# Reordering the start of the first GNN layer: degree trees, first-tile work and the interleave of aggregations, degree sums and weight products across VectorE, ScalarE and TensorE

A Trainium2 kernel in raw Bass, reviewed for correctness before it was run.

## The reference

~~~python
import numpy as np
import jax
import jax.numpy as jnp
def _softmax(x, axis=-1):
    return jax.nn.softmax(x, axis=axis)
def _gelu(x):
    return jax.nn.gelu(x, approximate=True)
def _silu(x):
    return jax.nn.silu(x)
def _sigmoid(x):
    return jax.nn.sigmoid(x)
def _layernorm(x, axis=-1, eps=1e-05):
    m = jnp.mean(x, axis=axis, keepdims=True)
    v = jnp.var(x, axis=axis, keepdims=True)
    return (x - m) / jnp.sqrt(v + eps)
def _scatter_add(tgt, idx, src, axis=0):
    return tgt.at[idx].add(src)
def _segment_sum(src, seg, n):
    return jax.ops.segment_sum(src, seg, n)
kernel_name = 'mk_gnn_resnorm_d2_gnn_r32_d7d7f8'
def setup_inputs(seed: int=0):
    np.random.seed(seed)
    _w = jnp.asarray
    def _rec_inputs():
        import jax
        import jax.numpy as jnp
        _gk = jax.random.key(seed)
        x = -0.0002117 + 1 * jax.random.normal(jax.random.fold_in(_gk, 1), (3125, 256), jnp.float32)
        src = jax.random.randint(jax.random.fold_in(_gk, 2), (50000,), 0, 3125, jnp.int32)
        dst = jax.random.randint(jax.random.fold_in(_gk, 3), (50000,), 0, 3125, jnp.int32)
        _o = jnp.argsort(dst, stable=True)
        src = src[_o]
        dst = dst[_o]
        return (x, src, dst)
    x, src, dst = _rec_inputs()
    def _L0_gnn_setup():
        import jax, jax.numpy as jnp
        import numpy as np
        N = 3125
        E = 100000
        IN_DIM = 256
        def _edge_vals(rows):
            deg = jnp.zeros((N,), dtype=jnp.float32).at[rows].add(1.0)
            deg = jnp.where(deg == 0, 1.0, deg)
            return 1.0 / deg[rows]
        def _layer(x, rows, cols, vals, W, b):
            neigh = jax.ops.segment_sum(vals[:, None] * x[cols], rows, num_segments=N)
            cat = jnp.concatenate([x, neigh], axis=1)
            return jax.nn.relu(cat @ W.T + b)
        key = jax.random.key(seed)
        k1, k2, k3, k4, k5 = jax.random.split(key, 5)
        features = jax.random.normal(k1, (N, IN_DIM), dtype=jnp.float32)
        rows = jax.random.randint(k2, (E,), 0, N, dtype=jnp.int64)
        cols = jax.random.randint(k3, (E,), 0, N, dtype=jnp.int64)
        s0 = 1.0 / np.sqrt(2 * IN_DIM)
        W0 = jax.random.normal(k4, (256, 2 * IN_DIM), dtype=jnp.float32) * s0
        b0 = jnp.zeros((256,), dtype=jnp.float32)
        s1 = 1.0 / np.sqrt(2 * 256)
        W1 = jax.random.normal(k5, (256, 2 * 256), dtype=jnp.float32) * s1
        b1 = jnp.zeros((256,), dtype=jnp.float32)
        return {'features': features, 'rows': rows, 'cols': cols, 'W0': W0, 'b0': b0, 'W1': W1, 'b1': b1}
    _L0_gnn_all = _L0_gnn_setup()
    _L0_gnn_in = {k: v for k, v in _L0_gnn_all.items() if k in ('W0', 'b0', 'W1', 'b1')}
    del _L0_gnn_all
    def _L1_gnn_setup():
        import jax, jax.numpy as jnp
        import numpy as np
        N = 3125
        E = 50000
        IN_FEATS = 256
        OUT_FEATS = 256
        MAXK = 32
        def _maxk(x, k):
            _, idx = jax.lax.top_k(x, k)
            rows = jnp.arange(x.shape[0])[:, None]
            mask = jnp.zeros_like(x).at[rows, idx].set(1.0)
            return x * mask
        key = jax.random.key(seed)
        k1, k2, k3, k4, k5 = jax.random.split(key, 5)
        feat = jax.random.normal(k1, (N, IN_FEATS), dtype=jnp.float32)
        W_self = jax.random.normal(k2, (IN_FEATS, OUT_FEATS), dtype=jnp.float32) * (1.0 / np.sqrt(IN_FEATS))
        W_neigh = jax.random.normal(k3, (IN_FEATS, OUT_FEATS), dtype=jnp.float32) * (1.0 / np.sqrt(IN_FEATS))
        src = jax.random.randint(k4, (E,), 0, N, dtype=jnp.int64)
        dst = jax.random.randint(k5, (E,), 0, N, dtype=jnp.int64)
        return {'feat': feat, 'W_self': W_self, 'W_neigh': W_neigh, 'src': src, 'dst': dst}
    _L1_gnn_all = _L1_gnn_setup()
    _L1_gnn_in = {k: v for k, v in _L1_gnn_all.items() if k in ('W_self', 'W_neigh')}
    del _L1_gnn_all
    return {'x': x, 'src': src, 'dst': dst, 'L0_gnn_W0': _L0_gnn_in['W0'], 'L0_gnn_b0': _L0_gnn_in['b0'], 'L0_gnn_W1': _L0_gnn_in['W1'], 'L0_gnn_b1': _L0_gnn_in['b1'], 'L1_gnn_W_self': _L1_gnn_in['W_self'], 'L1_gnn_W_neigh': _L1_gnn_in['W_neigh']}
def reference(x, src, dst, L0_gnn_W0, L0_gnn_b0, L0_gnn_W1, L0_gnn_b1, L1_gnn_W_self, L1_gnn_W_neigh):
    import jax
    import jax.numpy as jnp
    def _L0_gnn_ref(features, rows, cols, W0, b0, W1, b1):
        import jax, jax.numpy as jnp
        import numpy as np
        N = 3125
        E = 100000
        IN_DIM = 256
        def _edge_vals(rows):
            deg = jnp.zeros((N,), dtype=jnp.float32).at[rows].add(1.0)
            deg = jnp.where(deg == 0, 1.0, deg)
            return 1.0 / deg[rows]
        def _layer(x, rows, cols, vals, W, b):
            neigh = jax.ops.segment_sum(vals[:, None] * x[cols], rows, num_segments=N)
            cat = jnp.concatenate([x, neigh], axis=1)
            return jax.nn.relu(cat @ W.T + b)
        vals = _edge_vals(rows)
        x = _layer(features, rows, cols, vals, W0, b0)
        x = _layer(x, rows, cols, vals, W1, b1)
        return x
    def _L1_gnn_ref(feat, W_self, W_neigh, src, dst):
        import jax, jax.numpy as jnp
        import numpy as np
        N = 3125
        E = 50000
        IN_FEATS = 256
        OUT_FEATS = 256
        MAXK = 32
        def _maxk(x, k):
            _, idx = jax.lax.top_k(x, k)
            rows = jnp.arange(x.shape[0])[:, None]
            mask = jnp.zeros_like(x).at[rows, idx].set(1.0)
            return x * mask
        n = feat.shape[0]
        h_self = feat @ W_self
        h_neigh = feat @ W_neigh
        h_sparse = _maxk(h_neigh, MAXK)
        msg = h_sparse[src]
        summed = jax.ops.segment_sum(msg, dst, num_segments=n)
        deg = jax.ops.segment_sum(jnp.ones((src.shape[0],), dtype=feat.dtype), dst, num_segments=n)
        neigh = summed / jnp.maximum(deg, 1.0)[:, None]
        return h_self + neigh
    x = _layernorm(x + _L0_gnn_ref(x, src, dst, L0_gnn_W0, L0_gnn_b0, L0_gnn_W1, L0_gnn_b1), axis=-1)
    x = _layernorm(x + _L1_gnn_ref(x, L1_gnn_W_self, L1_gnn_W_neigh, src, dst), axis=-1)
    return x
_drawn_inputs = setup_inputs
def setup_inputs(seed=0):
    import zlib
    import numpy as np
    out = dict(_drawn_inputs(seed))
    spreads = {'L0_gnn_b0': (0.0, 0.1), 'L0_gnn_b1': (0.0, 0.1)}
    factors = {}
    for name, (base, spread) in spreads.items():
        noise = np.random.default_rng([zlib.crc32(name.encode()), seed]).standard_normal(out[name].shape)
        drawn = base * np.exp(spread * noise) if base else spread * noise
        out[name] = jnp.asarray(drawn.astype(out[name].dtype))
    for name, factor in factors.items():
        out[name] = (out[name] * factor).astype(out[name].dtype)
    return out
~~~

## The kernel before

This version passed the check below.

Parts that the change does not touch are left out, as marked.

~~~python
from contextlib import ExitStack
import concourse.bass as bass
from concourse import mybir
N, E, F = 3125, 50000, 256
P = 125
NT = N // P
CH = E // P
PARTS = ((0, 112), (112, P))
BOTH = 16 * len(PARTS)
SLAB = N + 3
G = 4
W = 25
WT = P // W
NW = N // W
QW = 5
QKEY = NT * QW
QN = N // QW
QJ = 2
QS = P
SETS = [(0, 7), (7, 13), (13, 19), (19, 25)]
FILLS = len(SETS)
EW = 5 * P
EWP = EW + 3
XC = [0, 7, 13, 19, 25]
PICKS = [(0, 125), (125, QN)]
OWN = {1: [0], 2: [1], 3: [2, 3]}
OWN.update((_t, [_t]) for _t in range(4, NT))
PACK = 128
KEEP = 4
KEY = NT * W
B0W = 13
EQ, EG = 4, CH // 4
YS = 2.0 ** 10
NSC = 8
NST = 16
PC = P + 1
REG = NT * PC
HELD = 8
CR = 6
ZG = 5
MAXK = 32
TINY = 2.0 ** -16
EPS = 1e-5
NEG = -3.0e38
ROUND = 12582912.0
TG = [4, 8, 5, 8]
TG0 = [0, 4, 12, 17]
DG = [(0, 9), (9, 17), (17, 25)]
F32, F16, I32, U16 = mybir.dt.float32, mybir.dt.float16, mybir.dt.int32, mybir.dt.uint16
ALU = mybir.AluOpType
ACT = mybir.ActivationFunctionType
X = mybir.AxisListType.X
ds = bass.ds
def gnn(nc, x, src, dst, w0, b0, w1, b1, wself, wneigh, out):
    ctx = ExitStack()
    with ctx:
        sem_names = set()
        def sem(name):
            assert name not in sem_names
            sem_names.add(name)
            return ctx.enter_context(nc.semaphore(name))
# ... lines 62 to 197 left out
        c_dram = nc.dram_tensor("c_dram", (NT, P, N), F16).ap()
        wparts_dram = nc.dram_tensor("wparts_dram", (2, 128, 8 * F), F16).ap()
        own_dram = nc.dram_tensor("own_dram", (NT, P, F), F32).ap()
        own1_dram = nc.dram_tensor("own1_dram", (NT, P, F), F32).ap()
        z_dram = nc.dram_tensor("z_dram", (NT, P, F), F32).ap()
        x_t = x.rearrange("(t p) f -> t p f", p=P)
        out_t = out.rearrange("(t p) f -> t p f", p=P)
        pair = [ctx.enter_context(nc.psum_tensor(f"pair{i}", [128, 8, 128], F32)) for i in range(2)]
        both = [t[:, :, :].rearrange("p (b w) c -> p b (w c)", b=2) for t in pair]
        bank = [pair[i // 2][:, 4 * (i % 2):4 * (i % 2) + 4, :].rearrange("p w c -> p (w c)") for i in range(4)]
        bank += [ctx.enter_context(nc.psum_tensor(f"bank{i}", [128, 512], F32)) for i in range(4, 8)]
# ... lines 209 to 268 left out
        def _(sp):
            def load_edges(j, e, first, more):
                by_row = e.rearrange("(p c) -> p c", c=EQ * P)
                sp.dma_start(edges_i[:, j, 0:EQ * P], by_row).then_inc(first, 16)
                sp.dma_start(edges_i[0:EG - 1, j, EQ * P:EW], by_row[1:EG, 0:P]).then_inc(more, 16)
                sp.dma_start(edges_i[EG - 1:EG, j, EQ * P:EW], by_row[0:1, 0:P]).then_inc(more, 16)
# ... lines 275 to 321 left out
            def load_own(l, T):
                k = l * NT + T
                if k > 1:
                    sp.wait_ge(t2_ready, k - 1)
                if l:
                    sp.wait_ge(own1_stored, 16 * T + 16)
                else:
                    sp.wait_ge(own_stored[T % 2], 16 * (T // 2 + 2))
                sp.dma_start(own_in[k % 2][:, :], (own_dram, own1_dram)[l][T]).then_inc(own_loaded[k % 2], 16)
            def turn(i):
                sp.wait_ge(y_ready if i >= NT else lo_ready, i % NT + 1)
                if i > 1:
                    sp.wait_ge(mm_done, i - 1)
                sp.dma_start_transpose(tr_sb[i % 2][:, :, :], part[i % 2][:, :]).then_inc(turned[i % 2], 16)
            def store_own1(T):
                sp.wait_ge(own1_copied, T + 1)
# ... lines 338 to 404 left out
        def _(pool):
# ... lines 406 to 412 left out
            nc.gpsimd.memset(ones_row[:, :], 1.0).then_inc(const_ready, 1)
            nc.gpsimd.memset(quint[:, EW:EWP], 0.0).then_inc(const_ready, 1)
            nc.gpsimd.memset(piece[:, :, EW:EWP], 0.0).then_inc(const_ready, 1)
            nc.gpsimd.memset(shift128[:, :], float(PACK)).then_inc(const_ready, 1)
# ... lines 417 to 454 left out
            def split_a0(t):
# ... lines 456 to 463 left out
                pool.wait_ge(a0_hi, t + 1)
                nc.gpsimd.tensor_tensor(xs[:, t, F:2 * F], a0, xs[:, t, 0:F], ALU.subtract).then_inc(a0_split, 1)
            pool.sem_inc(a0_split, 2)
            for t in range(NT):
                split_a0(t)
            def add_bias(k):
                pool.wait_ge(own_loaded[k % 2], 16 * (k // 2 + 1))
                nc.gpsimd.tensor_tensor(own_in[k % 2][:, :], own_in[k % 2][:, :], bias_sb[:, :], ALU.add).then_inc(own_biased, 1)
            for done in tr_free:
                pool.wait_ge(done, 2 * NT + 1)
            pool.wait_ge(a0_split, NT + 2)
            for i, t in enumerate(part):
                nc.gpsimd.memset(t[96:128, :], 0.0).then_inc(part_zeroed, 1)
                pool.wait_ge(part_zeroed, i + 1)
            pool.wait_ge(bias_loaded[0], 16)
            nc.gpsimd.tensor_tensor(bias_sb[:, :], bias_sb[:, :], scales[0:P, 1:2].broadcast_to([P, F]), ALU.mult
# ... lines 480 to 483 left out
            def y_low(T):
                pool.wait_ge(y_high, T + 1)
                out = part[(NT + T) % 2][0:P, :]
                nc.gpsimd.tensor_tensor(out[:, F:2 * F], t2[(NT + T) % 2][:, :], out[:, 0:F], ALU.subtract).then_inc(y_ready, 1)
            def sp_low(T):
                pool.wait_ge(sp_high, T + 1)
                nc.gpsimd.tensor_tensor(xs[:, T, F:2 * F], work[T % 2][:, :], xs[:, T, 0:F], ALU.subtract).then_inc(sp_ready, 1)
            pool.wait_ge(bias_loaded[1], 16)
            add_bias(NT)
# ... lines 493 to 500 left out
        NCONST = 23
        @block.vector
        def _(dve):
            done = [0]
            def step(ins):
                done[0] += 1
                ins.then_inc(dve_step, 1)
                dve.wait_ge(dve_step, done[0])
            v = nc.vector
            def whole_part(out, given, size, step):
                step(v.tensor_scalar(out, given, 1.0 / size, 0.5 / size - 0.5, ALU.mult, ALU.add))
                step(v.tensor_scalar(out, out, ROUND, -ROUND, ALU.add, ALU.add))
            def noted(ins):
                done[0] += 1
                ins.then_inc(dve_step, 1)
                return done[0]
            v.memset(warm[:, :], 1.0).then_inc(warm_ready, 1)
# ... lines 518 to 526 left out
            step(v.tensor_scalar(quint[:, 0:EW], rest[:, :], ROUND, -ROUND, ALU.add, ALU.add))
            v.scalar_tensor_tensor(rest[:, :], quint[:, 0:EW], -float(QW), edges_f[:, 1], ALU.mult, ALU.add).then_inc(pieces_in, 1)
            dve.wait_ge(floats_ready, 2)
            whole_part(block_no[:, :], edges_f[:, 0], P, step)
# ... lines 531 to 535 left out
            for g in range(EQ):
                v.tensor_scalar(pick[:, g, :], firsts[:, :], chunk_no[:, g:g + 1], None, ALU.is_equal).then_inc(pick_ready, 1)
            def unpack(k):
                lo, hi = PICKS[k]
# ... lines 540 to 546 left out
                v.scalar_tensor_tensor(row_src[:, lo:hi], row_key[:, lo:hi], -float(PACK), fold[:, lo:hi],
                                       ALU.mult, ALU.add).then_inc(cols_ready, 1)
            def count(k):
                lo, hi = PICKS[k]
                step(v.tensor_scalar(row_hit[:, lo:hi], row_key[:, lo:hi], 1.0, None, ALU.min))
# ... lines 552 to 605 left out
            def general_table():
                count = [0]
                def step(ins):
                    count[0] += 1
                    ins.then_inc(slow_step, 1)
                    dve.wait_ge(slow_step, count[0])
                dve.wait_ge(win_hot, 2 * FILLS)
                dve.wait_ge(win_done, FILLS)
# ... lines 614 to 622 left out
                for j in range(2):
                    for g in range(EQ):
                        last = v.tensor_scalar(wdiag[:, j, g, :], identf[0:EG, 0:EG], wlim[:, j, g:g + 1], None, ALU.mult)
                last.then_inc(diag_ready, 1)
                dve.wait_ge(keys_t, 1)
                step(v.memset(key_t[:, CH:CH + G], -1.0))
# ... lines 629 to 642 left out
                step(v.tensor_scalar(lim[:, 5:6], lim[:, 4:5], ROUND, -ROUND, ALU.add, ALU.add))
                v.tensor_scalar(lim[:, 6:7], lim[:, 5:6], 1.0, None, ALU.max).then_inc(win_lims, 1)
                dve.wait_ge(rows_t, 1)
                step(v.memset(rows[:, :, :], 0.0))
# ... lines 647 to 651 left out
            def bound_rows():
                dve.wait_ge(stat_psum, 1)
                v.tensor_reduce(stat_r[:, 0:1], bank[6][0:NST, 0:128], X, ALU.max).then_inc(stat_red, 1)
                v.tensor_reduce(stat_r[:, 1:2], bank[6][0:NST, 0:128], X, ALU.add).then_inc(stat_red, 1)
            def bounds():
                count = [0]
                def step(ins):
                    count[0] += 1
                    ins.then_inc(bound_step, 1)
                    dve.wait_ge(bound_step, count[0])
                dve.wait_ge(stat_row, 1)
                step(v.tensor_copy(sv[:, :, :], bank[6][0:1, 0:2 * NST].rearrange("p (a b) -> p a b", a=2)))
# ... lines 664 to 675 left out
                step(v.tensor_copy(srow[:, 0:NSC], sbits[:, 0:NSC].bitcast(F32)))
                v.tensor_scalar(srow[:, NSC:2 * NSC], svi[:, 0:NSC].bitcast(F32), 2.0 ** -14, None, ALU.mult).then_inc(scale_row, 1)
            def scales_out():
                dve.wait_ge(scale_psum, 1)
                v.tensor_copy(scales[:, :], bank[6][:, 32:32 + 2 * NSC]).then_inc(scale_ready, 1)
                dve.wait_ge(scale_ready, 1)
                v.tensor_tensor(unscale[:, 0:2], scales[:, NSC:NSC + 2], scales[:, NSC + 3:NSC + 5], ALU.mult
# ... lines 683 to 685 left out
                dve.wait_ge(unscale_ready, 2)
                v.tensor_tensor(unscale[:, 4:6], unscale[:, 0:2], scales[:, 1:NSC:6], ALU.mult).then_inc(unscale_ready, 1)
                v.tensor_tensor(unscale[:, 6:7], unscale[:, 3:4], scales[:, 2:3], ALU.mult).then_inc(unscale_ready, 1)
            def w_low(i):
                dve.wait_ge(w_hi, i + 1)
                hi, lo, w, by = halves(i)
                v.scalar_tensor_tensor(lo, w, by, hi, ALU.mult, ALU.subtract).then_inc(w_split, 1)
            def tr_copy(t, g):
                dve.wait_ge(tr_done, 4 * t + g + 1)
                v.tensor_copy(ct[:, TG0[g]:TG0[g] + TG[g], t, :], tr16[1][0:P, 0:TG[g], 0:PC]).then_inc(tr_free[1], 1)
            def general_hots(w):
                first = dve.value_load(table[0:1, 0, ds(w, 1)], min_val=0, max_val=CH)
                g0 = dve.value_load(table[0:1, 1, ds(w, 1)], min_val=0, max_val=NW * CH)
                g1 = dve.value_load(table[0:1, 1, ds(w + 1, 1)], min_val=0, max_val=NW * CH)
                off = woff[:, ds(w, 1)]
                with dve.Fori(g0, g1) as j:
                    chunk = nc.s_assert_within((j - g0) * G + first, 0, CH,
                                               skip_runtime_bounds_check_because="groups cover whole chunks up to the padding")
                    for k in range(G):
                        dve.wait_ge(jobs_done, j * G + k + 1)
                        v.tensor_scalar(src_hot[k][:, 0:P], iota16[0:P, 0:P], srcp_t[:, ds(chunk + k, 1)], None,
                                        ALU.is_equal)
                        v.tensor_scalar(key_hot[k][:, :], iota16[0:P, :], off, key_t[:, ds(chunk + k, 1)], ALU.add,
                                        ALU.is_equal).then_inc(hot_ready, 1)
            def sum_tree(T):
                count = [8 * T]
                def step(ins):
                    count[0] += 1
                    ins.then_inc(tree_step, 1)
                    dve.wait_ge(tree_step, count[0])
                quint = [region[T][:, 5 * PC * k:5 * PC * (k + 1)] for k in range(5)]
                step(v.tensor_tensor(tree[:, :], quint[0], quint[1], ALU.add))
                for k in range(2, 5):
                    step(v.tensor_tensor(tree[:, :], tree[:, :], quint[k], ALU.add))
                step(v.tensor_tensor(tree2[:, :], tree[:, 0:2 * PC], tree[:, 2 * PC:4 * PC], ALU.add))
                step(v.tensor_tensor(tree2[:, 0:PC], tree2[:, 0:PC], tree[:, 4 * PC:5 * PC], ALU.add))
                step(v.tensor_tensor(tree2[:, 0:PC], tree2[:, 0:PC], tree2[:, PC:2 * PC], ALU.add))
                if T > 1:
                    dve.wait_ge(deg_done, T - 1)
                step(v.tensor_copy(deg16[T % 2][:, 0, :], tree2[:, 0:PC]))
                v.tensor_tensor(deg16[T % 2][:, 1, :], tree2[:, 0:PC], deg16[T % 2][:, 0, :], ALU.subtract).then_inc(deg_split, 1)
            def first_trees():
                for free in tr_free:
                    dve.wait_ge(free, 2 * NT + 1)
                sum_tree(0)
                sum_tree(1)
            dve.wait_ge(matched_ready, 1)
            total = dve.value_load(matched[0:1, 0:1], min_val=0, max_val=E)
            with dve.If(total > E - 1):
                for t in range(1, NT):
                    more = t + 1 < NT
                    if more:
                        quick_hots(t + 1, 0)
                    if t == 1:
                        bound_rows()
                    if t == 2:
                        dve.wait_ge(cols_copied, 4)
                    tr_copy(t - 1, 1)
                    if more:
                        quick_hots(t + 1, 1)
                    if t == 2:
                        scales_out()
                    if 3 < t < 6:
                        w_low(2 * t - 8)
                    if more:
                        quick_hots(t + 1, 2)
                    if t == 1:
                        bounds()
                    if more:
                        quick_hots(t + 1, 3)
                    tr_copy(t - 1, 3)
                    if 3 < t < 6:
                        w_low(2 * t - 7)
                for g in (1, 3):
                    tr_copy(NT - 1, g)
                first_trees()
            with dve.If(total < E):
                general_table()
                clear_tr()
                bound_rows()
                bounds()
                scales_out()
                for u in range(WT):
                    general_hots(u)
                for i in range(4):
                    w_low(i)
                with dve.Fori(1, NT) as t:
                    for u in range(WT):
                        general_hots(t * WT + u)
                        if u == 1:
                            v.tensor_copy(xstage[:, :], xs32[:, ds(t - 1, 1), :].rearrange("p o f -> p (o f)")).then_inc(own_staged, 1)
                first_trees()
            def invert(T):
                dve.wait_ge(deg_done, T + 1)
                step(v.tensor_scalar(rdeg[0][:, T:T + 1], bank[7][0:P, T:T + 1], 1.0, None, ALU.max))
                step(v.reciprocal(rdeg[0][:, T:T + 1], rdeg[0][:, T:T + 1]))
                v.tensor_scalar(rdeg[1][:, T:T + 1], rdeg[0][:, T:T + 1], scales[0:P, NSC + 7:NSC + 8], None, ALU.mult
                                ).then_inc(deg_ready, 1)
            def first_half(l, T):
                k = l * NT + T
                dve.wait_ge(own_biased, k + 1)
                dve.wait_ge(deg_ready, T + 1)
                dve.wait_ge(agg_done, k + 1)
                return noted(v.scalar_tensor_tensor(t2[k % 2][:, :], agg[k % 3][0:P, 0:F], rdeg[l][:, T:T + 1],
                                                      own_in[k % 2][:, :], ALU.mult, ALU.add))
            def second_half(l, T):
                k = l * NT + T
                v.scalar_tensor_tensor(t2[k % 2][:, :], agg[k % 3][0:P, F:2 * F], rdeg[l][:, T:T + 1], t2[k % 2][:, :],
                                       ALU.mult, ALU.add).then_inc(t2_ready, 1)
            def a1_low(T):
                dve.wait_ge(a1_hi, T + 1)
                v.scalar_tensor_tensor(a1[:, T, F:2 * F], dense[T % 2][0:P, F:2 * F], unscale[0:P, 5:6], a1[:, T, 0:F],
                                       ALU.mult, ALU.subtract).then_inc(a1_lo, 1)
            invert(0)
            for T in range(NT):
                dve.wait_ge(dve_step, first_half(0, T))
                second_half(0, T)
                dve.wait_ge(hi_ready, T + 1)
                v.scalar_tensor_tensor(part[T % 2][0:P, F:2 * F], t2[T % 2][:, :], 0.0, part[T % 2][0:P, 0:F],
                                       ALU.max, ALU.subtract).then_inc(lo_ready, 1)
                if T + 1 < NT:
                    invert(T + 1)
                if T + 2 < NT:
                    sum_tree(T + 2)
                if T:
                    a1_low(T - 1)
            a1_low(NT - 1)
            dve.wait_ge(deg_summed, NT * len(DG))
            step(v.tensor_reduce(rdeg_dst[:, :], deg_part[:, :, :], X, ALU.add))
            step(v.tensor_scalar(rdeg_dst[:, :], rdeg_dst[:, :], 1.0, None, ALU.max))
            step(v.reciprocal(rdeg_dst[:, :], rdeg_dst[:, :]))
            step(v.tensor_scalar(rdeg_dst[:, :], rdeg_dst[:, :], scales[0:P, NSC + 2:NSC + 3], None, ALU.mult))
            def largest(T, r):
                b = T % 2
                if r == 0:
                    dve.wait_ge(hn_ready, T + 1)
                    if T > 1:
                        dve.wait_ge(sp_ready, T - 1)
                else:
                    dve.wait_ge(dve_step, replaced[T])
                found[T] = noted(v.max(m8[b][:, :], (work if r else hn)[b][:, :]))
            def replace(T, r):
                b = T % 2
                dve.wait_ge(dve_step, found[T])
                replaced[T] = noted(v.match_replace(work[b][:, :], m8[b][:, :], (work if r else hn)[b][:, :], NEG))
            def keep_largest(T):
                b = T % 2
                dve.wait_ge(dve_step, replaced[T])
                v.scalar_tensor_tensor(work[b][:, :], work[b][:, :], NEG, hn[b][:, :], ALU.is_equal, ALU.mult
                                       ).then_inc(sparse_ready, 1)
            found, replaced = {}, {}
            for T in range(NT):
# ... lines 838 to 840 left out
                if K >= 0:
                    largest(K, 0)
                dve.wait_ge(dve_step, half)
                second_half(1, T)
                if K >= 0:
                    replace(K, 0)
                dve.wait_ge(x_in_loaded[b], 16 * (T // 2 + 1))
                dve.wait_ge(t2_ready, NT + T + 1)
                v.scalar_tensor_tensor(t[:, :], t[:, :], 0.0, x_in[b][:, :], ALU.max, ALU.add).then_inc(x_read, 1)
                if K >= 0:
                    largest(K, 1)
                dve.wait_ge(x_read, T + 1)
                stats = noted(v.bn_stats(st6[b][:, :], t[:, :]))
                if K >= 0:
                    replace(K, 1)
                dve.wait_ge(dve_step, stats)
                v.bn_aggr(mv[b][:, :], st6[b][:, :]).then_inc(var_ready, 1)
                if K >= 0:
# ... lines 859 to 863 left out
                if K >= 0:
                    replace(K, 3)
                dve.wait_ge(dve_step, root)
                v.tensor_scalar(t[:, :], t[:, :], mv[b][:, 0:1], sd[b][:, 1:2], ALU.subtract, ALU.mult).then_inc(normed, 1)
                if K >= 0:
                    keep_largest(K)
# ... lines 870 to 874 left out
            for T in range(NT):
# ... lines 876 to 884 left out
                step(v.reciprocal(sd[b][:, 1:2], sd[b][:, 0:1]))
                v.tensor_scalar(z, z, mv[b][:, 0:1], sd[b][:, 1:2], ALU.subtract, ALU.mult).then_inc(o_ready, 1)
        @block.scalar
        def _(act):
# ... lines 889 to 983 left out
            def own_copy(t, par, m):
# ... lines 985 to 987 left out
                act.wait_ge(a0_split, t + 1)
                a.activation(own[:, par, :], bank[6][0:P, :], ACT.Copy, scale=scales[0:P, 1:2]).then_inc(own_copied, 1)
            def w_high(i):
                act.wait_ge(eye_added, 2)
# ... lines 992 to 1060 left out
            def part_free(i):
                if i > 1:
                    act.wait_ge(turned[i % 2], 16 * (i // 2))
            def h_high(T):
                act.wait_ge(t2_ready, T + 1)
                part_free(T)
                a.activation(part[T % 2][0:P, 0:F], t2[T % 2][:, :], ACT.Relu).then_inc(hi_ready, 1)
            def own1_out(T):
                act.wait_ge(mm_done, T + 1)
                if T:
                    act.wait_ge(own1_stored, 16 * T)
                ps = dense[T % 2]
                a.activation(own_st[:, :], ps[0:P, 0:F], ACT.Copy, scale=unscale[0:P, 1:2]).then_inc(own1_copied, 1)
                a.activation(a1[:, T, 0:F], ps[0:P, F:2 * F], ACT.Copy, scale=unscale[0:P, 5:6]).then_inc(a1_hi, 1)
            def degree(T, k):
                lo, hi = DG[k]
                if T or k:
                    act.wait_ge(deg_summed, len(DG) * T + k)
                a.activation(unread[:, 0:(hi - lo) * P].rearrange("p (b s) -> p b s", s=P), ct[:, lo:hi, T, 0:P], ACT.Copy, accum_out=deg_part[:, T, k:k + 1]).then_inc(deg_summed, 1)
            act.wait_ge(slab_stored[0], BOTH * 13)
            act.wait_ge(slab_stored[1], BOTH * 12)
            act.wait_ge(own_stored[0], 16 * 14)
            act.wait_ge(own_stored[1], 16 * 13)
            act.wait_ge(a0_split, NT + 2)
            act.wait_ge(own_done, NT)
            for free in tr_free:
                act.wait_ge(free, 2 * NT + 1)
            for k in range(len(DG)):
                degree(0, k)
            for T in range(NT):
                if T + 1 < NT:
                    degree(T + 1, 0)
                if T == 0:
                    act.wait_ge(part_zeroed, 2)
                    h_high(0)
                if T + 1 < NT:
                    degree(T + 1, 1)
                    degree(T + 1, 2)
                if T:
                    h_high(T)
                if T == NT - 2:
                    act.wait_ge(deg_summed, NT * len(DG))
                if T:
                    own1_out(T - 1)
            own1_out(NT - 1)
            def dense_out(T):
                act.wait_ge(mm_done, NT + T + 1)
                ps = dense[(NT + T) % 2]
                if T > 1:
                    act.wait_ge(sparse_ready, T - 1)
                a.activation(hn[T % 2][:, :], ps[0:P, F:2 * F], ACT.Copy, scale=unscale[0:P, 6:7]).then_inc(hn_ready, 1)
                if T > 1:
                    act.wait_ge(z_stored[T % 2], 16 * (T // 2))
# ... lines 1114 to 1118 left out
            def y_high_part(T):
                act.wait_ge(normed, T + 1)
                part_free(NT + T)
                a.activation(part[(NT + T) % 2][0:P, 0:F], t2[(NT + T) % 2][:, :], ACT.Copy).then_inc(y_high, 1)
            def sp_high_part(T):
                act.wait_ge(sparse_ready, T + 1)
# ... lines 1125 to 1141 left out
        def _(pe):
# ... lines 1143 to 1148 left out
            for g in range(EQ):
                pe.wait_ge(before_ready, g + 1)
                for out, lo, hi in ((bank[0], 0, 4 * P), (bank[1], 4 * P, QN)):
                    last = mm(out[0:EG, 0:hi - lo], ones_h[:, :], before[:, g, lo:hi], start=g == 0, stop=g == EQ - 1,
                              skip_group_check=True)
                    if g == EQ - 1:
                        last.then_inc(firsts_b, 1)
            def weights_t(l, h):
                for c in range(4):
                    last = nc.tensor.transpose(bank[6 + h][:, c * 128:(c + 1) * 128],
                                               w_nat[:, l, h, c * 128:(c + 1) * 128], identf[:, :])
                last.then_inc(wt_psum, 1)
            keep_clock(bank[3], 8)
            pe.wait_ge(w_loaded, 32)
# ... lines 1163 to 1168 left out
            for k, (lo, hi) in enumerate(PICKS):
                for blk in range(2):
                    out = both[1][:, blk, 0:hi - lo] if k else bank[4][:, blk * hi:(blk + 1) * hi]
                    mm(out, ones_row[:, :], minus_row[:, lo:hi], start=True, stop=False, skip_group_check=True)
                    for g in range(EQ):
# ... lines 1174 to 1180 left out
                        if k:
                            keep_clock(bank[7], 1)
                last.then_inc(picked, 1)
                if k == 0:
                    pe.wait_ge(wt_copied, 2)
            def fill(t, f):
# ... lines 1187 to 1190 left out
                if n >= 2:
                    t2, f2 = divmod(n - 2, FILLS)
                    if f2 == FILLS - 1:
                        pe.wait_ge(slab_ready, t2 + 1)
                    else:
                        pe.wait_ge(win_read, (FILLS - 1) * t2 + f2 + 1)
                for u in range(SETS[f][1] - SETS[f][0]):
                    last = mm(pair[f % 2][:, u, 0:QKEY], hots[f][:, u, 0, :], hots[f][:, u, 1, 1:QKEY + 1], start=True, stop=True,
                              skip_group_check=True)
                last.then_inc(win_done, 1)
            pe.wait_ge(wt_copied, 2)
            for f in range(FILLS):
# ... lines 1203 to 1209 left out
            for k in range(2):
                last = mm(bank[5][0:1, 0:1], hits[:, k:k + 1], onesq[:, 0:1], start=k == 0, stop=k == 1)
            last.then_inc(counted, 1)
            def general_table():
                pe.wait_ge(edge_keys, 2)
                for j, (m, b) in enumerate(((srcp, bank[0]), (key, bank[1]))):
                    for g in range(EQ):
                        last = nc.tensor.transpose(b[0:P, g * EG:(g + 1) * EG], m[:, g, :], identf[0:EG, 0:EG])
                last.then_inc(keys_t, 1)
                pe.wait_ge(diag_ready, 1)
                for j in range(2):
                    for g in range(EQ):
                        last = mm(bank[2 + j][0:P, g * EG:(g + 1) * EG], onesq[0:EG, :], wdiag[:, j, g, :],
                                  start=True, stop=True)
                last.then_inc(lims_b, 1)
                pe.wait_ge(win_lims, 1)
                mm(bank[4][0:1, 0:P], lim[:, 2:3], identf[0:P, 0:P], start=True, stop=True)
# ... lines 1227 to 1238 left out
            def scales_b():
                pe.wait_ge(scale_row, 1)
                mm(bank[6][:, 32:32 + 2 * NSC], onesf[:, :], srow[:, :], start=True, stop=True).then_inc(scale_psum, 1)
            pe.wait_ge(matched_ready, 1)
            pe.sem_inc(jobs_done, G)
# ... lines 1244 to 1262 left out
            def transposes(t, par, g):
                pe.wait_ge(slab_ready, t + 1)
                pe.wait_ge(tr_free[g % 2], 2 * t + g // 2 + 1)
                for i in range(TG[g]):
                    last = nc.tensor.transpose(tr16[g % 2][:, i, 0:P],
                                               slab[par][:, (TG0[g] + i) * P:(TG0[g] + i) * P + 128], ident16[:, 0:P])
                last.then_inc(tr_done, 1)
            def in_parts(out, lhs, w, halves=(0, 1)):
                for h in halves:
# ... lines 1272 to 1275 left out
            def own_transposes(t, rows_):
                for h in range(2):
                    last = nc.tensor.transpose(xp[:, h, :], rows_[:, h * 128:(h + 1) * 128], identx[:, :])
                last.then_inc(own_tp, 1)
            def next_transposes(t):
                if t in XC:
# ... lines 1282 to 1286 left out
            def own_product(t, h):
# ... lines 1288 to 1292 left out
                if h == 1:
                    last.then_inc(own_done, 1)
            def windows():
                for u in range(WT):
# ... lines 1297 to 1338 left out
                    if t == 1:
                        pe.wait_ge(bound_step, 1)
                    if t == 2:
                        pe.wait_ge(scale_ready, 1)
                    if t < 3:
                        own_product(own[0], 0)
                    if t < 4:
                        own_product(own[-1], 1)
                        next_transposes(own[-1] + 1)
                    transposes(t - 1, par, 3)
                for g in range(4):
                    transposes(NT - 1, 0, g)
            def block_of(T, t):
                return region[T][:, t * PC:t * PC + (128 if t < NT - 1 else P)]
            def aggregate(l, T, t0, t1):
                k = l * NT + T
                if t0 == 0 and k > 2:
                    pe.wait_ge(t2_ready, k - 2)
                for t in range(t0, t1):
                    lhs = block_of(T, t)
                    ins = mm(agg[k % 3][0:lhs.shape[1], :], lhs, parts[l][:, t, :], start=t == 0, stop=t == NT - 1,
                             skip_group_check=True)
                if t1 == NT:
                    ins.then_inc(agg_done, 1)
            def product(i):
                pe.wait_ge(turned[i % 2], 16 * (i // 2 + 1))
                if 1 < i < NT + 2:
                    pe.wait_ge(a1_lo, i - 1)
                elif i > 1:
                    pe.wait_ge(z_copied, i - NT - 1)
                    pe.wait_ge(hn_ready, i - NT - 1)
                pe.wait_ge(w_in[i // NT], 16)
                in_parts(dense[i % 2][:, :], lambda k: tr_sb[i % 2][:, k, :], w_lay).then_inc(mm_done, 1)
            def degrees(T):
                pe.wait_ge(deg_split, T + 1)
                if T:
                    pe.wait_ge(deg_ready, T)
                mm(bank[7][0:P, T:T + 1], deg16[T % 2][:, 0, 0:P], ones16[:, :], start=True, stop=False, skip_group_check=True)
                mm(bank[7][0:P, T:T + 1], deg16[T % 2][:, 1, 0:P], ones16[:, :], start=False, stop=True, skip_group_check=True
                   ).then_inc(deg_done, 1)
            def layer_start():
                pe.wait_ge(a0_split, NT)
                for free in tr_free:
                    pe.wait_ge(free, 2 * (NT - 1) + 1)
                aggregate(0, 0, 0, NT - 2)
                aggregate(0, 1, 0, 9)
                for free in tr_free:
                    pe.wait_ge(free, 2 * NT + 1)
                pe.wait_ge(a0_split, NT + 2)
                aggregate(0, 0, NT - 2, NT)
                degrees(0)
                aggregate(0, 1, 9, NT)
                degrees(1)
                aggregate(0, 2, 0, 9)
            total = pe.value_load(matched[0:1, 0:1], min_val=0, max_val=E)
            with pe.If(total > E - 1):
                fills()
                layer_start()
            with pe.If(total < E):
                pe.wait_ge(win_read, FILLS - 1)
                general_table()
                bounds_t()
                bounds_row()
                scales_b()
                windows()
                transposes(NT - 1, 0, 0)
                own_transposes(NT - 1, xs32[:, NT - 1, :])
                transposes(NT - 1, 0, 1)
                transposes(NT - 1, 0, 2)
                transposes(NT - 1, 0, 3)
                own_product(NT - 1, 0)
                own_product(NT - 1, 1)
                layer_start()
            aggregate(0, 2, 9, 20)
            degrees(2)
            aggregate(0, 2, 20, NT)
            product(0)
            aggregate(0, 3, 0, 8)
            product(1)
            aggregate(0, 3, 8, 17)
            degrees(3)
            aggregate(0, 3, 17, NT)
            product(2)
            degrees(4)
            for T in range(4, NT):
                aggregate(0, T, 0, NT)
                if T + 1 < NT:
                    degrees(T + 1)
                product(T - 1)
            pe.wait_ge(a1_lo, NT - 2)
            aggregate(1, 0, 0, 20)
            product(NT - 1)
            aggregate(1, 0, 20, NT - 2)
            aggregate(1, 1, 0, 14)
            pe.wait_ge(a1_lo, NT)
            aggregate(1, 0, NT - 2, NT)
            aggregate(1, 1, 14, NT)
            for T in range(2, NT):
                aggregate(1, T, 0, NT)
                product(NT + T - 2)
            def last_sum(T, b0_, b1_):
                if b0_ == 0:
                    pe.wait_ge(c_loaded[T % CR], BOTH * (T // CR + 1))
                    if T >= 8:
                        pe.wait_ge(n3_read, T - 7)
                for b in range(b0_, b1_):
                    lhs = region[home(T)][:, b * P:b * P + (128 if b < NT - 1 else P)]
# ... lines 1446 to 1449 left out
            pe.wait_ge(sp_ready, 20)
            pe.wait_ge(deg_ready, NT)
            pe.wait_ge(t2_ready, 2 * NT - 2)
            last_sum(0, 0, 20)
            last_sum(1, 0, 8)
            product(2 * NT - 2)
            last_sum(1, 8, 20)
            pe.wait_ge(t2_ready, 2 * NT)
            last_sum(2, 0, 8)
            product(2 * NT - 1)
# ... lines 1460 to 1473 left out
_INS = ["x", "src", "dst", "L0_gnn_W0", "L0_gnn_b0", "L0_gnn_W1", "L0_gnn_b1", "L1_gnn_W_self", "L1_gnn_W_neigh"]
def kernel(**inputs):
# ... lines 1476 to 1481 left out
    for name in _INS:
        a = _np.ascontiguousarray(inputs[name])
        arrays[f"in_{name}_dram"] = a
        args.append(nc.dram_tensor(f"in_{name}_dram", a.shape, _mybir.dt.from_np(a.dtype), kind="ExternalInput").ap())
    out = nc.dram_tensor("out_dram", (N, F), _mybir.dt.float32, kind="ExternalOutput").ap()
# ... lines 1487 to 1490 left out
~~~

## The change

The change tightens the start of layer 0. VectorE finishes tile 0 (degree inverse, both halves of the sum, low half of the split) inside each table branch, and ScalarE serves tile 0 before the dst-degree sums. The first add of each degree tree from tile 3 on is issued early, to fill the wait for ScalarE. On TensorE, a `LATE` table places the weight product and degree sum part-way through the early aggregations, so TensorE need not wait for the transposed activations.

~~~diff
--- before.py
+++ after.py
@@ -38,8 +38,9 @@
 HELD = 8
 CR = 6
 ZG = 5
 MAXK = 32
+LATE = {4: 9, 5: 8, 6: 6, 7: 4, 8: 2, 9: 0}
 TINY = 2.0 ** -16
 EPS = 1e-5
 NEG = -3.0e38
 ROUND = 12582912.0
@@ -706,16 +707,21 @@
                         v.tensor_scalar(src_hot[k][:, 0:P], iota16[0:P, 0:P], srcp_t[:, ds(chunk + k, 1)], None,
                                         ALU.is_equal)
                         v.tensor_scalar(key_hot[k][:, :], iota16[0:P, :], off, key_t[:, ds(chunk + k, 1)], ALU.add,
                                         ALU.is_equal).then_inc(hot_ready, 1)
-            def sum_tree(T):
+            def tree_ends(T, first, last):
                 count = [8 * T]
                 def step(ins):
                     count[0] += 1
                     ins.then_inc(tree_step, 1)
                     dve.wait_ge(tree_step, count[0])
                 quint = [region[T][:, 5 * PC * k:5 * PC * (k + 1)] for k in range(5)]
-                step(v.tensor_tensor(tree[:, :], quint[0], quint[1], ALU.add))
+                if first:
+                    v.tensor_tensor(tree[:, :], quint[0], quint[1], ALU.add).then_inc(tree_step, 1)
+                if not last:
+                    return
+                count[0] += 1
+                dve.wait_ge(tree_step, count[0])
                 for k in range(2, 5):
                     step(v.tensor_tensor(tree[:, :], tree[:, :], quint[k], ALU.add))
                 step(v.tensor_tensor(tree2[:, :], tree[:, 0:2 * PC], tree[:, 2 * PC:4 * PC], ALU.add))
                 step(v.tensor_tensor(tree2[:, 0:PC], tree2[:, 0:PC], tree[:, 4 * PC:5 * PC], ALU.add))
@@ -723,13 +729,39 @@
                 if T > 1:
                     dve.wait_ge(deg_done, T - 1)
                 step(v.tensor_copy(deg16[T % 2][:, 0, :], tree2[:, 0:PC]))
                 v.tensor_tensor(deg16[T % 2][:, 1, :], tree2[:, 0:PC], deg16[T % 2][:, 0, :], ALU.subtract).then_inc(deg_split, 1)
-            def first_trees():
+            def invert(T):
+                dve.wait_ge(deg_done, T + 1)
+                step(v.tensor_scalar(rdeg[0][:, T:T + 1], bank[7][0:P, T:T + 1], 1.0, None, ALU.max))
+                step(v.reciprocal(rdeg[0][:, T:T + 1], rdeg[0][:, T:T + 1]))
+                v.tensor_scalar(rdeg[1][:, T:T + 1], rdeg[0][:, T:T + 1], scales[0:P, NSC + 7:NSC + 8], None, ALU.mult
+                                ).then_inc(deg_ready, 1)
+            def first_half(l, T):
+                k = l * NT + T
+                dve.wait_ge(own_biased, k + 1)
+                dve.wait_ge(deg_ready, T + 1)
+                dve.wait_ge(agg_done, k + 1)
+                return noted(v.scalar_tensor_tensor(t2[k % 2][:, :], agg[k % 3][0:P, 0:F], rdeg[l][:, T:T + 1],
+                                                      own_in[k % 2][:, :], ALU.mult, ALU.add))
+            def second_half(l, T):
+                k = l * NT + T
+                v.scalar_tensor_tensor(t2[k % 2][:, :], agg[k % 3][0:P, F:2 * F], rdeg[l][:, T:T + 1], t2[k % 2][:, :],
+                                       ALU.mult, ALU.add).then_inc(t2_ready, 1)
+            def low_half(T):
+                dve.wait_ge(hi_ready, T + 1)
+                v.scalar_tensor_tensor(part[T % 2][0:P, F:2 * F], t2[T % 2][:, :], 0.0, part[T % 2][0:P, 0:F],
+                                       ALU.max, ALU.subtract).then_inc(lo_ready, 1)
+            def layer_begin():
                 for free in tr_free:
                     dve.wait_ge(free, 2 * NT + 1)
-                sum_tree(0)
-                sum_tree(1)
+                tree_ends(0, True, True)
+                tree_ends(1, True, True)
+                invert(0)
+                dve.wait_ge(dve_step, first_half(0, 0))
+                second_half(0, 0)
+                low_half(0)
+            ahead = done[0]
             dve.wait_ge(matched_ready, 1)
             total = dve.value_load(matched[0:1, 0:1], min_val=0, max_val=E)
             with dve.If(total > E - 1):
                 for t in range(1, NT):
@@ -757,9 +789,10 @@
                     if 3 < t < 6:
                         w_low(2 * t - 7)
                 for g in (1, 3):
                     tr_copy(NT - 1, g)
-                first_trees()
+                layer_begin()
+            done[0] = ahead
             with dve.If(total < E):
                 general_table()
                 clear_tr()
                 bound_rows()
@@ -773,41 +806,25 @@
                     for u in range(WT):
                         general_hots(t * WT + u)
                         if u == 1:
                             v.tensor_copy(xstage[:, :], xs32[:, ds(t - 1, 1), :].rearrange("p o f -> p (o f)")).then_inc(own_staged, 1)
-                first_trees()
-            def invert(T):
-                dve.wait_ge(deg_done, T + 1)
-                step(v.tensor_scalar(rdeg[0][:, T:T + 1], bank[7][0:P, T:T + 1], 1.0, None, ALU.max))
-                step(v.reciprocal(rdeg[0][:, T:T + 1], rdeg[0][:, T:T + 1]))
-                v.tensor_scalar(rdeg[1][:, T:T + 1], rdeg[0][:, T:T + 1], scales[0:P, NSC + 7:NSC + 8], None, ALU.mult
-                                ).then_inc(deg_ready, 1)
-            def first_half(l, T):
-                k = l * NT + T
-                dve.wait_ge(own_biased, k + 1)
-                dve.wait_ge(deg_ready, T + 1)
-                dve.wait_ge(agg_done, k + 1)
-                return noted(v.scalar_tensor_tensor(t2[k % 2][:, :], agg[k % 3][0:P, 0:F], rdeg[l][:, T:T + 1],
-                                                      own_in[k % 2][:, :], ALU.mult, ALU.add))
-            def second_half(l, T):
-                k = l * NT + T
-                v.scalar_tensor_tensor(t2[k % 2][:, :], agg[k % 3][0:P, F:2 * F], rdeg[l][:, T:T + 1], t2[k % 2][:, :],
-                                       ALU.mult, ALU.add).then_inc(t2_ready, 1)
+                layer_begin()
             def a1_low(T):
                 dve.wait_ge(a1_hi, T + 1)
                 v.scalar_tensor_tensor(a1[:, T, F:2 * F], dense[T % 2][0:P, F:2 * F], unscale[0:P, 5:6], a1[:, T, 0:F],
                                        ALU.mult, ALU.subtract).then_inc(a1_lo, 1)
-            invert(0)
             for T in range(NT):
-                dve.wait_ge(dve_step, first_half(0, T))
-                second_half(0, T)
-                dve.wait_ge(hi_ready, T + 1)
-                v.scalar_tensor_tensor(part[T % 2][0:P, F:2 * F], t2[T % 2][:, :], 0.0, part[T % 2][0:P, 0:F],
-                                       ALU.max, ALU.subtract).then_inc(lo_ready, 1)
+                if T:
+                    dve.wait_ge(dve_step, first_half(0, T))
+                    second_half(0, T)
+                if T + 2 < NT:
+                    tree_ends(T + 2, True, False)
+                if T:
+                    low_half(T)
                 if T + 1 < NT:
                     invert(T + 1)
                 if T + 2 < NT:
-                    sum_tree(T + 2)
+                    tree_ends(T + 2, False, True)
                 if T:
                     a1_low(T - 1)
             a1_low(NT - 1)
             dve.wait_ge(deg_summed, NT * len(DG))
@@ -1076,8 +1093,10 @@
                 lo, hi = DG[k]
                 if T or k:
                     act.wait_ge(deg_summed, len(DG) * T + k)
                 a.activation(unread[:, 0:(hi - lo) * P].rearrange("p (b s) -> p b s", s=P), ct[:, lo:hi, T, 0:P], ACT.Copy, accum_out=deg_part[:, T, k:k + 1]).then_inc(deg_summed, 1)
+            act.wait_ge(part_zeroed, 2)
+            h_high(0)
             act.wait_ge(slab_stored[0], BOTH * 13)
             act.wait_ge(slab_stored[1], BOTH * 12)
             act.wait_ge(own_stored[0], 16 * 14)
             act.wait_ge(own_stored[1], 16 * 13)
@@ -1089,11 +1108,8 @@
                 degree(0, k)
             for T in range(NT):
                 if T + 1 < NT:
                     degree(T + 1, 0)
-                if T == 0:
-                    act.wait_ge(part_zeroed, 2)
-                    h_high(0)
                 if T + 1 < NT:
                     degree(T + 1, 1)
                     degree(T + 1, 2)
                 if T:
@@ -1353,8 +1369,10 @@
             def aggregate(l, T, t0, t1):
                 k = l * NT + T
                 if t0 == 0 and k > 2:
                     pe.wait_ge(t2_ready, k - 2)
+                if t0 == t1:
+                    return
                 for t in range(t0, t1):
                     lhs = block_of(T, t)
                     ins = mm(agg[k % 3][0:lhs.shape[1], :], lhs, parts[l][:, t, :], start=t == 0, stop=t == NT - 1,
                              skip_group_check=True)
@@ -1388,9 +1406,9 @@
                 aggregate(0, 0, NT - 2, NT)
                 degrees(0)
                 aggregate(0, 1, 9, NT)
                 degrees(1)
-                aggregate(0, 2, 0, 9)
+                aggregate(0, 2, 0, NT)
             total = pe.value_load(matched[0:1, 0:1], min_val=0, max_val=E)
             with pe.If(total > E - 1):
                 fills()
                 layer_start()
@@ -1408,24 +1426,25 @@
                 transposes(NT - 1, 0, 3)
                 own_product(NT - 1, 0)
                 own_product(NT - 1, 1)
                 layer_start()
-            aggregate(0, 2, 9, 20)
-            degrees(2)
-            aggregate(0, 2, 20, NT)
             product(0)
             aggregate(0, 3, 0, 8)
-            product(1)
-            aggregate(0, 3, 8, 17)
-            degrees(3)
-            aggregate(0, 3, 17, NT)
-            product(2)
-            degrees(4)
+            degrees(2)
+            aggregate(0, 3, 8, NT)
             for T in range(4, NT):
-                aggregate(0, T, 0, NT)
-                if T + 1 < NT:
-                    degrees(T + 1)
-                product(T - 1)
+                late = LATE.get(T, NT)
+                aggregate(0, T, 0, late)
+                if T in LATE:
+                    product(T - 2)
+                    degrees(T - 1)
+                    aggregate(0, T, late, NT)
+                if T + 1 not in LATE:
+                    if T in LATE:
+                        degrees(T)
+                    if T + 1 < NT:
+                        degrees(T + 1)
+                    product(T - 1)
             pe.wait_ge(a1_lo, NT - 2)
             aggregate(1, 0, 0, 20)
             product(NT - 1)
             aggregate(1, 0, 20, NT - 2)
~~~

## The check

The check is the build for the chip, then a run in the instruction-level simulator with its race detector on. The run must end, and the outputs must be finite and agree with the reference within bounds. The ways it can end:

A. it passes
B. a data race: two accesses to the same memory (SBUF, PSUM or DRAM) that nothing orders, a PSUM bank conflict among them
C. a semaphore race: a wait that different increments can meet, or an increment or clear that is not ordered with a wait and can change what the wait sees
D. deadlock or hang: instructions wait on each other for ever, whether the build finds the cycle, the simulator stops, or the run times out
E. NaN or inf turns up in an output or on the way
F. wrong values: finite, but they differ from the reference by more than the check allows
G. a read of memory that was never written or still holds another tile's data, or an access out of bounds
H. the build refuses the kernel: no space, an operand or instruction that the hardware rules do not allow, or a check of the builder such as low-precision accumulation
I. the chip stops the program with an error

## The review, before the run

**VectorE counters.** `tree_ends` keeps eight `tree_step` increments per tile. The first add increments without waiting, and the second call waits for `8*T + 1`. The earlier tree's reads of `tree` were all waited for, so the early write is safe.

`layer_begin` adds three `dve_step` counts (two in `invert`, one in `first_half`). `done[0] = ahead` gives both branches the same base. The visible helpers inside the branches use their own counters. `quick_hots` is not shown, but separate counters are the pattern.

**ScalarE.** `h_high(0)` now precedes the waits on `slab_stored` and `own_stored`. It needs `part_zeroed` 2 and `t2_ready` 1, and neither depends on a later ScalarE instruction. If `part` shared memory with a slab, the Pool memset of `part` rows 96 to 127 would probably have raced already. `deg_summed` keeps its order.

**Degrees on TensorE.** `degrees` runs 0 and 1 in `layer_start`, then 2. The loop gives 3 to 8 for T = 4..9, then 9 and 10 at T = 9, then 11 to 24. That is each tile once, and `deg_split` and `deg_ready` can meet each call. `bank[7]` stays ordered by `deg_ready` and `deg_done`.

**Aggregations.** Each tile covers 0 to NT. `aggregate(0, 9, 0, 0)` only waits and returns. The three `agg` banks are still guarded by `t2_ready >= k - 2`.

**Products on TensorE: the place that deserves the least trust.** The old order was `product(0)`, `product(1)`, `product(2)`, then `product(T - 1)` for T = 4..24, then `product(NT - 1)`. That is 25 products.

The new order starts with `product(0)`. For T = 4..9, `product(T - 2)` gives 2, 3, 4, 5, 6, 7. At T = 9, `product(T - 1)` gives 8. T = 10..24 gives 9 to 23, and `product(NT - 1)` gives 24. The lines `product(1)` and `product(2)` were removed, and the loop restores only 2. `product(1)` is never issued, so layer 0 makes 24 increments of `mm_done`.

**What follows from the shift.**
- `product(2)` raises `mm_done` to 2, so `own1_out(1)` passes its wait and reads `dense[1]`, which no product has filled. It takes whatever an earlier phase left there. Tile 1 of `own1` and `a1` is then wrong.
- That read is ordered. `product(3)` rewrites `dense[1]` only after `a1_lo >= 2`. `turn(3)` follows `turn(1)` through `part_free(3)`, `hi_ready` and `lo_ready`. So no race appears there.
- From then on, `own1_out(T)` needs `mm_done >= T + 1`, which `product(T + 1)` now supplies. `product(T + 1)` needs `a1_lo >= T`, so the visible chain limps forward through the middle tiles.

**The end of layer 0.** After `product(24)`, `mm_done` is 24. `own1_out(23)` and `a1_low(23)` run, so `a1_lo` is 24. TensorE then reaches `pe.wait_ge(a1_lo, NT)`, which needs 25.

VectorE's `a1_low(24)` waits for `a1_hi` 25. ScalarE's `own1_out(24)` waits for `mm_done` 25. The next increment comes from `product(NT + T - 2)` at T = 2, which TensorE issues only after that wait. TensorE, ScalarE and VectorE therefore wait in a ring.

The hidden order of `store_own1` against `turn` on the sync queue could close a similar ring sooner. Even without the ring, `dense_out(24)` wants 50 where only 49 would be made.

**Which failure is first.** The stale read of `dense[1]` precedes the hang. All eight banks are used in earlier phases, so finite leftovers are likelier than NaN, and no output can be compared because the run never ends.

Chances: A 2%, B 4%, C 2%, D 78%, E 6%, F 3%, G 4%, H 1%, I 0%.

Forecast: D

## The result

The version read memory that it had not written, or went out of bounds.

~~~text
RuntimeError: Attempt to read data for psum tensor bank4 (id: 3) accessed memory that's partially uninitialized
~~~

## The repair

A later version passed the same check. Against the failing version:

~~~diff
--- before.py
+++ after.py
@@ -33,19 +33,20 @@
 YS = 2.0 ** 10
 NSC = 8
 NST = 16
 PC = P + 1
 REG = NT * PC
 HELD = 8
 CR = 6
 ZG = 5
 MAXK = 32
-LATE = {4: 9, 5: 8, 6: 6, 7: 4, 8: 2, 9: 0}
+LATE = {1: (4, 9), 2: (5, 6), 3: (6, 3), 4: (6, 24), 5: (7, 21), 6: (8, 18), 7: (9, 15), 8: (10, 11), 9: (11, 8),
+        10: (12, 5), 11: (13, 2)}
 TINY = 2.0 ** -16
 EPS = 1e-5
 NEG = -3.0e38
 ROUND = 12582912.0
 TG = [4, 8, 5, 8]
 TG0 = [0, 4, 12, 17]
 DG = [(0, 9), (9, 17), (17, 25)]
 F32, F16, I32, U16 = mybir.dt.float32, mybir.dt.float16, mybir.dt.int32, mybir.dt.uint16
 ALU = mybir.AluOpType
@@ -1364,20 +1365,18 @@
                     transposes(t - 1, par, 3)
                 for g in range(4):
                     transposes(NT - 1, 0, g)
             def block_of(T, t):
                 return region[T][:, t * PC:t * PC + (128 if t < NT - 1 else P)]
             def aggregate(l, T, t0, t1):
                 k = l * NT + T
                 if t0 == 0 and k > 2:
                     pe.wait_ge(t2_ready, k - 2)
-                if t0 == t1:
-                    return
                 for t in range(t0, t1):
                     lhs = block_of(T, t)
                     ins = mm(agg[k % 3][0:lhs.shape[1], :], lhs, parts[l][:, t, :], start=t == 0, stop=t == NT - 1,
                              skip_group_check=True)
                 if t1 == NT:
                     ins.then_inc(agg_done, 1)
             def product(i):
                 pe.wait_ge(turned[i % 2], 16 * (i // 2 + 1))
                 if 1 < i < NT + 2:
@@ -1425,28 +1424,26 @@
                 transposes(NT - 1, 0, 2)
                 transposes(NT - 1, 0, 3)
                 own_product(NT - 1, 0)
                 own_product(NT - 1, 1)
                 layer_start()
             product(0)
             aggregate(0, 3, 0, 8)
             degrees(2)
             aggregate(0, 3, 8, NT)
+            placed = {at: i for i, at in LATE.items()}
             for T in range(4, NT):
-                late = LATE.get(T, NT)
-                aggregate(0, T, 0, late)
-                if T in LATE:
-                    product(T - 2)
-                    degrees(T - 1)
-                    aggregate(0, T, late, NT)
-                if T + 1 not in LATE:
-                    if T in LATE:
-                        degrees(T)
+                for b in range(NT):
+                    if (T, b) in placed:
+                        degrees(placed[T, b] + 2)
+                        product(placed[T, b])
+                    aggregate(0, T, b, b + 1)
+                if T - 1 not in LATE:
                     if T + 1 < NT:
                         degrees(T + 1)
                     product(T - 1)
             pe.wait_ge(a1_lo, NT - 2)
             aggregate(1, 0, 0, 20)
             product(NT - 1)
             aggregate(1, 0, 20, NT - 2)
             aggregate(1, 1, 0, 14)
             pe.wait_ge(a1_lo, NT)
~~~

## Which parts matter

Each of these was run through the same check:

- only the part of the repair at lines 1373 to 1374 (from `if t0 == t1:`) of the failing version: read memory that it had not written, or went out of bounds, as before
- only the part of the repair at lines 1434 to 1443 (from `for T in range(4, NT):`) of the failing version: deadlocked ("DeadlockException: Deadlock detected! / simulate(): machine quiescent with 26 timeline(s) still parked — deadlock: /   core 0 I-10907: parked on SemWait { wait: SyncWait { sync_type: semaphore, id: 188, ant_name: Some("deg_split"), wait_mode: sem_ge_imm, wait_value: Some(6), wait_reg: None }, receive_overhead_ns: 12 }")
- the repair without its part at lines 42 to 42 (from `LATE = {4: 9, 5: 8, 6: 6, 7: 4, 8: 2, 9: 0}`) of the failing version: deadlocked ("DeadlockException: Deadlock detected! / simulate(): machine quiescent with 26 timeline(s) still parked — deadlock: /   core 0 I-10907: parked on SemWait { wait: SyncWait { sync_type: semaphore, id: 188, ant_name: Some("deg_split"), wait_mode: sem_ge_imm, wait_value: Some(6), wait_reg: None }, receive_overhead_ns: 12 }")
- the repair without its part at lines 1373 to 1374 (from `if t0 == t1:`) of the failing version: passed the check

## Why

**The fault.** TensorE never issues `product(1)`.

- The old schedule called `product(0)`, `product(1)` and `product(2)`. Its loop then called `product(T - 1)` for T = 4..24, giving 3 to 23, and `product(NT - 1)` gave 24. That is 25 products.
- The change removes both `product(1)` and `product(2)`. In the new loop T = 4..9 call `product(T - 2)`, giving 2 to 7.
- T = 9 also calls `product(T - 1)`, giving 8, because 10 is not in `LATE`. T = 10..24 give 9 to 23, and 24 follows. That is 24 products, with 1 missing.

**How the message arises.** `product(i)` fills `dense[i % 2]` and raises `mm_done`, which counts products without naming them.

1. `product(0)` brings `mm_done` to 1, and `own1_out(0)` reads `dense[0]`.
2. `product(2)` fills `dense[0]` again and brings `mm_done` to 2.
3. `own1_out(1)` waits with `act.wait_ge(mm_done, T + 1)`, which is now met, and reads `ps = dense[T % 2]`, that is `dense[1]`. No product has written it.
4. `product(3)` cannot fill it first. It waits for `a1_lo` 2, which `a1_low(1)` gives only after `own1_out(1)` has raised `a1_hi` to 2.

The tool names `bank4`. The lines that bind `dense` to banks are left out, so `dense[1]` being `bank[4]` is inferred. As far as the printed writes show, it fits the word "partially"; other writers of that bank, such as the transposes into `tr16`, whose place is left out too, cannot be excluded. The row picks write `bank[4][:, blk * hi:(blk + 1) * hi]` with hi = 125, which is columns 0 to 249. The first activation of `own1_out` reads `ps[0:P, 0:F]`, columns 0 to 255.

**What removes it.** The new `LATE` and the new loop do so together. `LATE` now maps a product to a tile and block, and its first entry `1: (4, 9)` restores `product(1)`. Entries 1 to 11 are issued at their places, T = 13..24 give 12 to 23, and `product(NT - 1)` gives 24, so every product is issued once. `degrees(placed[T, b] + 2)` gives 3 to 13, and the loop gives 14 to 24. This cures the fault, because each `mm_done` count again stands for the product its waiter reads.

**What the part runs decide.**

- Removing `if t0 == t1:` alone left the failure as it was, and the repair passed without that part. It has nothing to do with the fault.
- The new loop with the old `LATE` deadlocked, both alone and with the other part. There `placed` has integer keys, so no `(T, b)` matches, and at T = 4 TensorE goes from the aggregation straight to `degrees(5)`, which waits for `deg_split` 6.
- In code order, VectorE's trip T = 2 runs `invert(3)` before it finishes tree 4. `invert(3)` waits for `deg_done` 4, which `degrees(3)` would give, and that call has been skipped. `deg_split` therefore stands at 4. TensorE waits for VectorE, and VectorE waits for a sum that TensorE never issues.
- The new `LATE` with the failing loop was not run.

**A smaller repair, not run.** Adding `product(1)` after `aggregate(0, 3, 8, NT)` in the failing version would restore the count of 25 and the order 0, 1, 2.

**Not settled.** The message names no instruction, and which activation raised it is inferred. The hang that 24 increments would cause later, at `pe.wait_ge(a1_lo, NT)` if the hidden order of the sync queue does not cause one sooner, was never reached, because the run had already stopped.

## On a chip

Yes, it would do harm. By the Trainium skill's PSUM page nothing resets PSUM data within a process, so `own1_out(1)` would take leftovers as tile 1's product without any error. By the printed code, TensorE would later wait at `pe.wait_ge(a1_lo, NT)`, which needs a 25th `mm_done` that TensorE issues only after that wait, unless the hidden order of the sync queue stopped the run sooner; neither was run on a chip.

## The review in hindsight

The review named the cause, the missing `product(1)`, and even the read that most likely raised the error: "`own1_out(1)` passes its wait and reads `dense[1]`, which no product has filled". It also said that this read comes before the hang. It then chose D.

The step that went wrong is "All eight banks are used in earlier phases, so finite leftovers are likelier than NaN". That takes a bank that was touched for one whose read columns were all written, and no extents were compared.

The printed lines gave reason for doubt. The row picks fill 250 columns of `bank[4]`, the count fills only `bank[5][0:1, 0:1]`, and `own1_out` reads 0 to 255 and then 256 to 511. The binding of `dense` is left out, so the bank itself could not be known. Having placed the read first, the review needed to show full coverage before giving G only 4%.

## What to carry to other kernels

When a change moves unrolled calls into a loop with a table, write out the list of indices before and after and check that each appears exactly once. A counting semaphore does not say which producer raised it, so a skipped one can let the next satisfy the wait while the consumer reads a buffer that nobody filled. When a read without its producer comes before a later hang, compare the columns it reads with the columns earlier phases wrote; a bank having been used does not make it written.
